# A change to a kernel

A Trainium2 kernel in Tile for eight cores. Each change is traced through the code before it is run; then its result is given, and at the end why.

## The inputs

From the reference program:

~~~python
kernel_name = 'mk_adj_preln_d2_adj_r2_bf4812'
~~~

The reference program's inputs, by name, type and shape, before any split over the cores:

~~~text
x: bfloat16 [8192, 128]
adj: bfloat16 [8192, 8192]
L0_gnn_h: bfloat16 [8192, 128]
L1_gnn_W_msg: bfloat16 [128, 128]
L1_gnn_b_msg: bfloat16 [128]
L1_gnn_W_ih: bfloat16 [384, 128]
L1_gnn_W_hh: bfloat16 [384, 128]
L1_gnn_b_ih: bfloat16 [384]
L1_gnn_b_hh: bfloat16 [384]
~~~

## The kernel

This version passes the check below.

~~~python
from concourse import mybir
import concourse.bass as bass
BF = mybir.dt.bfloat16
F32 = mybir.dt.float32
ACT = mybir.ActivationFunctionType
ALU = mybir.AluOpType
ENG = mybir.EngineType
CORES = ("core_a", "core_b", "hbm")
def input_shard_spec():
    return {"adj": (CORES, None), "x": (CORES, None), "L0_gnn_h": (CORES, None)}
def kernel(tc, ins, outs):
    nc = tc.nc
    adj, x, h = ins["adj"], ins["x"], ins["L0_gnn_h"]
    out = outs[0]
    def rows(ap):
        return ap.rearrange("(p t) f -> p (t f)", t=8)
    adj_v = adj.rearrange("(m b e) (R q k) -> b R e q m k", m=128, b=4, e=2, R=8, q=4)
    out_v = out.rearrange("(R p b e) f -> b p R (e f)", R=8, p=128, b=4, e=2)
    with (
        tc.sbuf_pool(name="big", bufs=1) as big,
        tc.sbuf_pool(name="land", bufs=5) as land,
        tc.sbuf_pool(name="const", bufs=1) as cp,
        tc.sbuf_pool(name="work", bufs=2) as wp,
        tc.sbuf_pool(name="gates", bufs=1) as gp,
        tc.psum_pool(name="psl1", bufs=1) as psl1,
        tc.psum_pool(name="psl0", bufs=2) as psl0,
        tc.psum_pool(name="psg", bufs=2) as psg,
        tc.psum_pool(name="pst", bufs=2) as pst,
    ):
        T = [big.tile([128, 32, 256], F32, name=f"T{b}") for b in range(4)]
        H0 = [big.tile([128, 8, 512], BF, name=f"H0_{k}") for k in range(2)]
        H1 = [big.tile([128, 8, 256], BF, name=f"H1_{b}") for b in range(4)]
        Y = [H0[b // 2][:, :, (b % 2) * 256 : (b % 2) * 256 + 256] for b in range(4)]
        xo = cp.tile([128, 8, 128], BF, name="xo")
        nc.sync.dma_start(out=xo[:].rearrange("p t f -> p (t f)"), in_=rows(x))
        ho = cp.tile([128, 8, 128], BF, name="ho")
        eps = cp.tile([128, 4], F32, name="eps")
        mhalf = cp.tile([128, 4], F32, name="mhalf")
        warm = cp.tile([128, 1], F32, name="warm")
        nc.gpsimd.memset(mhalf[:], -0.5)
        def rstd_of(mv, n):
            rs = wp.tile([128, n], F32, name=f"rs{n}")
            nc.gpsimd.tensor_scalar_add(out=rs[:], in0=mv[:, :, 1], scalar1=1e-5)
            rp = wp.tile([128, n], F32, name=f"rp{n}")
            nc.gpsimd.tensor_tensor(out=rp[:], in0=rs[:], in1=mhalf[:, 0:n], op=ALU.pow)
            nm = wp.tile([128, n], F32, name=f"nm{n}")
            nc.gpsimd.tensor_mul(out=nm[:], in0=mv[:, :, 0], in1=rp[:])
            nn = wp.tile([128, n], F32, name=f"nn{n}")
            nc.gpsimd.tensor_scalar_mul(out=nn[:], in0=nm[:], scalar1=-1.0)
            return rp, nn
        def stats(src, n):
            st = wp.tile([128, n, 6], F32, name=f"st{n}")
            mv = wp.tile([128, n, 2], F32, name=f"mv{n}")
            for t in range(n):
                nc.vector.bn_stats(out=st[:, t, :], in_=src[:, t, :])
            for t in range(n):
                nc.vector.bn_aggr(out=mv[:, t, :], in_=st[:, t, :])
            return mv
        h0 = cp.tile([128, 8, 128], BF, name="h0")
        with (
            tc.collective(
                replica_groups=[list(range(8))], shared_outs=[t[:] for t in H0 + H1], sems=10
            ) as cc,
            tc.manual_schedule(engines={ENG.PE, ENG.DVE, ENG.Activation, ENG.Pool}),
        ):
            def gather(k, dst, src):
                n = cc.remote_dma_broadcast_einops(dst, src, remote_sem=cc.sems[k], repeat="R p c -> S p R c")
                cc.wait_inc(cc.sems[k], n, acquire=[dst])
            nc.vector.memset(warm[:], 0.0)
            nc.scalar.activation(warm[:], warm[:], ACT.Sigmoid)
            mvs = [stats(xo[:, 4 * k : 4 * k + 4, :], 4) for k in range(2)]
            for k in range(2):
                rp, nn = rstd_of(mvs[k], 4)
                hk = h0[:, 4 * k : 4 * k + 4, :]
                for t in range(4):
                    nc.vector.tensor_scalar(
                        out=hk[:, t, :], in0=xo[:, 4 * k + t, :], scalar1=rp[:, t : t + 1], scalar2=nn[:, t : t + 1],
                        op0=ALU.mult, op1=ALU.add,
                    )
                nc.vector.tensor_scalar_max(out=hk, in0=hk, scalar1=0.0)
                gather(k, H0[k][:], hk.rearrange("p t f -> p (t f)"))
            wn = cp.tile([128, 7, 128], BF, name="wn")
            bmsg = cp.tile([128, 1], BF, name="bmsg")
            bmsgf = cp.tile([128, 1], F32, name="bmsgf")
            bb = cp.tile([128, 512], BF, name="bb")
            ones = cp.tile([128, 128], BF, name="ones")
            wt = cp.tile([128, 8, 128], BF, name="wt")
            idf = cp.tile([128, 128], F32, name="idf")
            idb = cp.tile([128, 128], BF, name="idb")
            nc.gpsimd.memset(idf[:], 0.0)
            nc.gpsimd.affine_select(
                out=idf[:], in_=idf[:], compare_op=ALU.not_equal, fill=1.0, base=0,
                pattern=[[-1, 128]], channel_multiplier=1,
            )
            nc.gpsimd.memset(bb[:], 0.0)
            nc.gpsimd.memset(ones[:], 0.0)
            nc.gpsimd.memset(ones[0:2, :], 1.0)
            nc.gpsimd.memset(wt[:, 4, :], 0.0)
            nc.gpsimd.dma_start(out=ho[:].rearrange("p t f -> p (t f)"), in_=rows(h))
            nc.gpsimd.dma_start(out=wn[:, 0, :], in_=ins["L1_gnn_W_msg"][:, :])
            nc.gpsimd.dma_start(out=wn[:, 1:4, :], in_=ins["L1_gnn_W_ih"].rearrange("(t p) f -> p t f", p=128))
            nc.gpsimd.dma_start(out=wn[:, 4:7, :], in_=ins["L1_gnn_W_hh"].rearrange("(t p) f -> p t f", p=128))
            nc.gpsimd.dma_start(out=bmsg[:], in_=ins["L1_gnn_b_msg"].rearrange("(p o) -> p o", o=1))
            b_ih = ins["L1_gnn_b_ih"].rearrange("(o p) -> o p", o=1)
            b_hh = ins["L1_gnn_b_hh"].rearrange("(o p) -> o p", o=1)
            nc.gpsimd.dma_start(out=bb[0:1, 0:384], in_=b_ih)
            nc.gpsimd.dma_start(out=bb[1:2, 0:256], in_=b_hh[:, 0:256])
            nc.gpsimd.dma_start(out=bb[1:2, 384:512], in_=b_hh[:, 256:384])
            wihT = wt[:, 1:5, :].rearrange("p t f -> p (t f)")
            whhT = wt[:, 5:8, :].rearrange("p t f -> p (t f)")
            def weight_transposes():
                for t in range(7):
                    tp = pst.tile([128, 256], F32, name="tp")
                    tpb = tp[:].bitcast(BF)[:, 0:128]
                    nc.tensor.transpose(tpb, wn[:, t, :], idb[:])
                    nc.scalar.copy(out=wt[:, t if t < 4 else t + 1, :], in_=tpb)
                nc.scalar.copy(out=bmsgf[:], in_=bmsg[:])
            base = cp.tile([128, 8, 128], F32, name="base")
            x1 = base
            h1 = cp.tile([128, 8, 128], BF, name="h1")
            h1T = cp.tile([128, 8, 128], BF, name="h1T")
            acc1t = [psl1.tile([128, 512], F32, name=f"acc1_{b}") for b in range(2)]
            acc1 = [acc1t[b % 2][:, (b // 2) * 256 : (b // 2) * 256 + 256] for b in range(4)]
            def adjT(b, R, c, e):
                return T[b][:, 4 * R + c, :].bitcast(BF).rearrange("p (i e) -> p i e", e=2)[:, :, e]
            def load(b, R):
                for e in range(2):
                    A = land.tile([128, 4, 256], BF, name="A")
                    nc.sync.dma_start(out=A[:], in_=adj_v[b, R, e])
                    nc.vector.transpose(
                        out=T[b][:, 4 * R : 4 * R + 4, 128 * e : 128 * e + 128].rearrange("p c (r s) -> p s c r", s=4),
                        in_=A[:].rearrange("p s k -> p (s k)").bitcast(F32).rearrange("p (s r c) -> p s c r", s=4, c=4),
                    )
            def l0_mm(b, R, acc):
                for t in range(8):
                    nc.tensor.matmul(
                        acc[:], lhsT=H0[t // 4][:, R, (t % 4) * 128 : (t % 4) * 128 + 128], rhs=adjT(b, R, t // 2, t % 2),
                        start=(R == 0 and t == 0), stop=(R == 7 and t == 7),
                    )
            def post_copy(b, acc):
                agg = wp.tile([128, 256], F32, name="agg")
                nc.scalar.activation(agg[:], acc[:], ACT.Copy, scale=0.9)
                return agg
            def post_rest(b, agg):
                tp = pst.tile([128, 256], F32, name="tp")
                for e in range(2):
                    nc.tensor.transpose(tp[:, e * 128 : e * 128 + 128], agg[:, e * 128 : e * 128 + 128], idf[:])
                xb = x1[:, 2 * b : 2 * b + 2, :]
                nc.vector.tensor_add(
                    out=xb, in0=base[:, 2 * b : 2 * b + 2, :], in1=tp[:].rearrange("p (t f) -> p t f", t=2)
                )
                hb = h1[:, 2 * b : 2 * b + 2, :]
                rp, nn = rstd_of(stats(xb, 2), 2)
                for t in range(2):
                    nc.scalar.activation(hb[:, t, :], xb[:, t, :], ACT.Relu, bias=nn[:, t : t + 1], scale=rp[:, t : t + 1])
                gather(2 + b, H1[b][:], hb.rearrange("p t f -> p (t f)"))
            def h1_transposes(b):
                tp = pst.tile([128, 256], F32, name="tp")
                tpb = tp[:].bitcast(BF)[:, 0:256]
                for e in range(2):
                    nc.tensor.transpose(tpb[:, e * 128 : e * 128 + 128], h1[:, 2 * b + e, :], idb[:])
                nc.scalar.copy(out=h1T[:, 2 * b : 2 * b + 2, :].rearrange("p t f -> p (t f)"), in_=tpb)
            seen = [0] * 4
            def l1_mm(c, b):
                for R in range(8):
                    for e in range(2):
                        nc.tensor.matmul(
                            acc1[b], lhsT=H1[c][:, R, e * 128 : e * 128 + 128], rhs=adjT(b, R, c, e),
                            start=(seen[b] == 0 and b < 2), stop=(seen[b] == 63), skip_group_check=True,
                        )
                        seen[b] += 1
            def gru_pre(b):
                gs = []
                for e in range(2):
                    g = psg.tile([128, 512], F32, name="g")
                    hT = h1T[:, 2 * b + e, :]
                    nc.tensor.matmul(g[:], lhsT=ones[:], rhs=bb[:], start=True, stop=False)
                    nc.tensor.matmul(g[:, 0:256], lhsT=hT, rhs=whhT[:, 0:256], start=False, stop=False, skip_group_check=True)
                    nc.tensor.matmul(g[:, 384:512], lhsT=hT, rhs=whhT[:, 256:384], start=False, stop=False, skip_group_check=True)
                    gs.append(g)
                return gs
            def l1_agg(b):
                aggb = wp.tile([128, 256], BF, name="aggb")
                nc.scalar.copy(out=aggb[:], in_=acc1[b])
                return aggb
            def l1_msg(b, aggb):
                mp = pst.tile([128, 256], F32, name="tp")
                nc.tensor.matmul(mp[:], lhsT=wt[:, 0, :], rhs=aggb[:], start=True, stop=True)
                msg = wp.tile([128, 256], BF, name="msg")
                nc.scalar.activation(msg[:], mp[:], ACT.Relu, bias=bmsgf[:])
                return msg
            def l1_gates(b, gs, msg):
                for e in range(2):
                    nc.tensor.matmul(gs[e][:], lhsT=msg[:, e * 128 : e * 128 + 128], rhs=wihT, start=False, stop=True)
                yb = wp.tile([128, 2, 128], BF, name="yb")
                rz, zc, w2, n2, nn, p1 = [
                    [gp.tile([128, w], F32, name=f"{nm}{e}") for e in range(2)]
                    for nm, w in (("rz", 256), ("zc", 128), ("w2", 128), ("n2", 128), ("nn", 128), ("p1", 128))
                ]
                for e in range(2):
                    nc.scalar.activation(rz[e][:], gs[e][:, 0:256], ACT.Sigmoid)
                    nc.vector.tensor_mul(out=n2[e][:], in0=rz[e][:, 0:128], in1=gs[e][:, 384:512])
                    nc.vector.tensor_add(out=n2[e][:], in0=n2[e][:], in1=gs[e][:, 256:384])
                for e in range(2):
                    nc.scalar.activation(nn[e][:], n2[e][:], ACT.Tanh)
                for e in range(2):
                    t = 2 * b + e
                    nc.vector.tensor_scalar(out=zc[e][:], in0=rz[e][:, 128:256], scalar1=-1.0, scalar2=1.0, op0=ALU.mult, op1=ALU.add)
                    nc.vector.tensor_mul(out=w2[e][:], in0=rz[e][:, 128:256], in1=h1[:, t, :])
                    nc.vector.tensor_add(out=w2[e][:], in0=w2[e][:], in1=x1[:, t, :])
                for e in range(2):
                    nc.vector.tensor_mul(out=p1[e][:], in0=nn[e][:], in1=zc[e][:])
                    nc.vector.tensor_add(out=yb[:, e, :], in0=p1[e][:], in1=w2[e][:])
                gather(6 + b, Y[b], yb[:].rearrange("p t f -> p (t f)"))
                nc.sync.dma_start(out=out_v[b], in_=Y[b])
            ahead = [(b, R) for b in range(4) for R in range(8)]
            def load_next(n=1):
                for _ in range(n):
                    if ahead:
                        load(*ahead.pop(0))
            fill = {17: [(0, 0)], 20: [(0, 1)], 25: [(1, 0)], 28: [(1, 1)]}
            done = [c for v in fill.values() for c in v]
            load_next(4)
            nc.vector.tensor_copy(out=idb[:], in_=idf[:])
            load_next(4)
            nc.vector.scalar_tensor_tensor(out=base[:], in0=ho[:], scalar=0.1, in1=xo[:], op0=ALU.mult, op1=ALU.add)
            agg = None
            for k in range(32):
                b, R = divmod(k, 8)
                if R == 0:
                    acc = psl0.tile([128, 256], F32, name="acc0")
                lead = {0: 10, 1: 9}.get(b, 9)
                while ahead and 32 - len(ahead) < min(32, k + (3 if b == 0 else 2)):
                    load_next()
                l0_mm(b, R, acc)
                if b > 0 and R == 0:
                    post_rest(b - 1, agg)
                if b == 1 and R == 2:
                    weight_transposes()
                if b > 0 and R == 4:
                    h1_transposes(b - 1)
                for cb in fill.get(k, []):
                    l1_mm(*cb)
                if R == 7:
                    agg = post_copy(b, acc)
            todo = [(c, b) for b in range(4) for c in range(3) if (c, b) not in done]
            l1_mm(*todo.pop(0))
            post_rest(3, agg)
            early = [cb for cb in todo if cb[0] < 2]
            for cb in early[:3]:
                l1_mm(*cb)
                todo.remove(cb)
            h1_transposes(3)
            pend = None
            for b in range(4):
                for cb in [cb for cb in todo if cb[1] == b]:
                    l1_mm(*cb)
                    todo.remove(cb)
                    if pend:
                        l1_gates(*pend)
                        pend = None
                if b == 0:
                    for cb in [cb for cb in todo if cb[1] == 3][:2]:
                        l1_mm(*cb)
                        todo.remove(cb)
                if pend:
                    l1_gates(*pend)
                    pend = None
                gs = gru_pre(b)
                l1_mm(3, b)
                aggb = l1_agg(b)
                nxt = [cb for cb in todo if cb[1] == b + 1]
                if nxt:
                    l1_mm(*nxt[0])
                    todo.remove(nxt[0])
                msg = l1_msg(b, aggb)
                pend = (b, gs, msg)
            l1_gates(*pend)
~~~

## The check

Each version is built for the chip and then run in the instruction-level simulator with its race detector on. The run must end, and the outputs must be finite and agree with the reference within bounds. A version can fail by a data race, a semaphore race, a deadlock, NaN or inf, wrong values, a read of memory that it has not written, or a refusal by the build. The simulator fills memory that was never written with NaN and refuses most reads of bytes that still belong to an earlier tile. Tile gives a tile its slot at its first write; tiles of one tag take their slots in the order in which the code first writes them, while other ready work may be reordered; a deadlock over slots is found when the kernel is built.

## Change 1, to the kernel above

~~~diff
--- before.py
+++ after.py
@@ -24,7 +24,7 @@
         tc.sbuf_pool(name="gates", bufs=1) as gp,
         tc.psum_pool(name="psl1", bufs=1) as psl1,
         tc.psum_pool(name="psl0", bufs=2) as psl0,
-        tc.psum_pool(name="psg", bufs=2) as psg,
+        tc.psum_pool(name="psg", bufs=1) as psg,
         tc.psum_pool(name="pst", bufs=2) as pst,
     ):
         T = [big.tile([128, 32, 256], F32, name=f"T{b}") for b in range(4)]
@@ -32,22 +32,15 @@
         H1 = [big.tile([128, 8, 256], BF, name=f"H1_{b}") for b in range(4)]
         Y = [H0[b // 2][:, :, (b % 2) * 256 : (b % 2) * 256 + 256] for b in range(4)]
         xo = cp.tile([128, 8, 128], BF, name="xo")
-        nc.sync.dma_start(out=xo[:].rearrange("p t f -> p (t f)"), in_=rows(x))
+        x_rows = rows(x)
+        for k in range(2):
+            nc.sync.dma_start(
+                out=xo[:, 4 * k : 4 * k + 4, :].rearrange("p t f -> p (t f)"), in_=x_rows[:, 512 * k : 512 * k + 512]
+            )
         ho = cp.tile([128, 8, 128], BF, name="ho")
-        eps = cp.tile([128, 4], F32, name="eps")
-        mhalf = cp.tile([128, 4], F32, name="mhalf")
+        h0 = cp.tile([128, 8, 128], BF, name="h0")
+        eps = cp.tile([128, 1], F32, name="eps")
         warm = cp.tile([128, 1], F32, name="warm")
-        nc.gpsimd.memset(mhalf[:], -0.5)
-        def rstd_of(mv, n):
-            rs = wp.tile([128, n], F32, name=f"rs{n}")
-            nc.gpsimd.tensor_scalar_add(out=rs[:], in0=mv[:, :, 1], scalar1=1e-5)
-            rp = wp.tile([128, n], F32, name=f"rp{n}")
-            nc.gpsimd.tensor_tensor(out=rp[:], in0=rs[:], in1=mhalf[:, 0:n], op=ALU.pow)
-            nm = wp.tile([128, n], F32, name=f"nm{n}")
-            nc.gpsimd.tensor_mul(out=nm[:], in0=mv[:, :, 0], in1=rp[:])
-            nn = wp.tile([128, n], F32, name=f"nn{n}")
-            nc.gpsimd.tensor_scalar_mul(out=nn[:], in0=nm[:], scalar1=-1.0)
-            return rp, nn
         def stats(src, n):
             st = wp.tile([128, n, 6], F32, name=f"st{n}")
             mv = wp.tile([128, n, 2], F32, name=f"mv{n}")
@@ -56,7 +49,6 @@
             for t in range(n):
                 nc.vector.bn_aggr(out=mv[:, t, :], in_=st[:, t, :])
             return mv
-        h0 = cp.tile([128, 8, 128], BF, name="h0")
         with (
             tc.collective(
                 replica_groups=[list(range(8))], shared_outs=[t[:] for t in H0 + H1], sems=10
@@ -66,25 +58,51 @@
             def gather(k, dst, src):
                 n = cc.remote_dma_broadcast_einops(dst, src, remote_sem=cc.sems[k], repeat="R p c -> S p R c")
                 cc.wait_inc(cc.sems[k], n, acquire=[dst])
-            nc.vector.memset(warm[:], 0.0)
+            def load(b, R):
+                for e in range(2):
+                    if (b, R) in EXTRA:
+                        A = EXTRA[b, R][e]
+                    else:
+                        A = land.tile([128, 4, 256], BF, name="A")[:]
+                    nc.sync.dma_start(out=A, in_=adj_v[b, R, e])
+                    yield
+                    nc.vector.transpose(
+                        out=T[b][:, 4 * R : 4 * R + 4, 128 * e : 128 * e + 128].rearrange("p c (r s) -> p s c r", s=4),
+                        in_=A.rearrange("p s k -> p (s k)").bitcast(F32).rearrange("p (s r c) -> p s c r", s=4, c=4),
+                    )
+            EXTRA = {(0, R): [H1[2 + R].rearrange("p (h s) k -> p h s k", h=2)[:, e] for e in range(2)] for R in range(2)}
+            nc.vector.memset(eps[:], 1e-5)
+            nc.vector.memset(warm[:], 1.0)
+            nc.scalar.activation(warm[:], warm[:], ACT.Sqrt)
+            mvs, rss = [], []
+            for k in range(2):
+                mvs.append(stats(xo[:, 4 * k : 4 * k + 4, :], 4))
+                sd = wp.tile([128, 4], F32, name="sd")
+                nc.scalar.activation(sd[:], mvs[k][:, :, 1], ACT.Sqrt, bias=eps[:])
+                rs = wp.tile([128, 4], F32, name="rs4")
+                rss.append((sd, rs))
+            nc.vector.reciprocal(out=rss[0][1][:], in_=rss[0][0][:])
+            for t in range(4):
+                nc.vector.tensor_scalar(
+                    out=h0[:, t, :], in0=xo[:, t, :], scalar1=mvs[0][:, t, 0:1], scalar2=rss[0][1][:, t : t + 1],
+                    op0=ALU.subtract, op1=ALU.mult,
+                )
+            nc.vector.tensor_scalar_max(out=h0[:, 0:4, :], in0=h0[:, 0:4, :], scalar1=0.0)
+            gather(0, H0[0][:], h0[:, 0:4, :].rearrange("p t f -> p (t f)"))
+            nc.vector.reciprocal(out=rss[1][1][:], in_=rss[1][0][:])
+            nn4 = wp.tile([128, 4], F32, name="nn4")
+            nc.vector.scalar_tensor_tensor(
+                out=nn4[:], in0=mvs[1][:, :, 0], scalar=-1.0, in1=rss[1][1][:], op0=ALU.mult, op1=ALU.mult
+            )
+            for t in range(4):
+                nc.scalar.activation(
+                    h0[:, 4 + t, :], xo[:, 4 + t, :], ACT.Relu, bias=nn4[:, t : t + 1], scale=rss[1][1][:, t : t + 1]
+                )
+            gather(1, H0[1][:], h0[:, 4:8, :].rearrange("p t f -> p (t f)"))
             nc.scalar.activation(warm[:], warm[:], ACT.Sigmoid)
-            mvs = [stats(xo[:, 4 * k : 4 * k + 4, :], 4) for k in range(2)]
-            for k in range(2):
-                rp, nn = rstd_of(mvs[k], 4)
-                hk = h0[:, 4 * k : 4 * k + 4, :]
-                for t in range(4):
-                    nc.vector.tensor_scalar(
-                        out=hk[:, t, :], in0=xo[:, 4 * k + t, :], scalar1=rp[:, t : t + 1], scalar2=nn[:, t : t + 1],
-                        op0=ALU.mult, op1=ALU.add,
-                    )
-                nc.vector.tensor_scalar_max(out=hk, in0=hk, scalar1=0.0)
-                gather(k, H0[k][:], hk.rearrange("p t f -> p (t f)"))
-            wn = cp.tile([128, 7, 128], BF, name="wn")
-            bmsg = cp.tile([128, 1], BF, name="bmsg")
-            bmsgf = cp.tile([128, 1], F32, name="bmsgf")
-            bb = cp.tile([128, 512], BF, name="bb")
-            ones = cp.tile([128, 128], BF, name="ones")
+            wn = cp.tile([128, 8, 128], BF, name="wn")
             wt = cp.tile([128, 8, 128], BF, name="wt")
+            bias = cp.tile([128, 4], F32, name="bias")
             idf = cp.tile([128, 128], F32, name="idf")
             idb = cp.tile([128, 128], BF, name="idb")
             nc.gpsimd.memset(idf[:], 0.0)
@@ -92,29 +110,30 @@
                 out=idf[:], in_=idf[:], compare_op=ALU.not_equal, fill=1.0, base=0,
                 pattern=[[-1, 128]], channel_multiplier=1,
             )
-            nc.gpsimd.memset(bb[:], 0.0)
-            nc.gpsimd.memset(ones[:], 0.0)
-            nc.gpsimd.memset(ones[0:2, :], 1.0)
-            nc.gpsimd.memset(wt[:, 4, :], 0.0)
+            nc.gpsimd.memset(wn[:, 7, :], 0.0)
             nc.gpsimd.dma_start(out=ho[:].rearrange("p t f -> p (t f)"), in_=rows(h))
             nc.gpsimd.dma_start(out=wn[:, 0, :], in_=ins["L1_gnn_W_msg"][:, :])
             nc.gpsimd.dma_start(out=wn[:, 1:4, :], in_=ins["L1_gnn_W_ih"].rearrange("(t p) f -> p t f", p=128))
             nc.gpsimd.dma_start(out=wn[:, 4:7, :], in_=ins["L1_gnn_W_hh"].rearrange("(t p) f -> p t f", p=128))
-            nc.gpsimd.dma_start(out=bmsg[:], in_=ins["L1_gnn_b_msg"].rearrange("(p o) -> p o", o=1))
-            b_ih = ins["L1_gnn_b_ih"].rearrange("(o p) -> o p", o=1)
-            b_hh = ins["L1_gnn_b_hh"].rearrange("(o p) -> o p", o=1)
-            nc.gpsimd.dma_start(out=bb[0:1, 0:384], in_=b_ih)
-            nc.gpsimd.dma_start(out=bb[1:2, 0:256], in_=b_hh[:, 0:256])
-            nc.gpsimd.dma_start(out=bb[1:2, 384:512], in_=b_hh[:, 256:384])
-            wihT = wt[:, 1:5, :].rearrange("p t f -> p (t f)")
-            whhT = wt[:, 5:8, :].rearrange("p t f -> p (t f)")
+            nc.gpsimd.dma_start(out=wn[0:3, 7, :], in_=ins["L1_gnn_b_ih"].rearrange("(o p) -> o p", o=3))
+            nc.gpsimd.dma_start(out=wn[3:6, 7, :], in_=ins["L1_gnn_b_hh"].rearrange("(o p) -> o p", o=3))
+            nc.gpsimd.dma_start(out=wn[6:7, 7, :], in_=ins["L1_gnn_b_msg"].rearrange("(o p) -> o p", o=1))
+            wmT = wt[:, 0, :]
+            wihT = [wt[:, 1 + i, :] for i in range(3)]
+            whhT = [wt[:, 4 + i, :] for i in range(3)]
+            bcol = cp.tile([128, 7], F32, name="bcol")
+            b_r, b_z = bias[:, 0:1], bias[:, 1:2]
+            b_in, b_hn, b_msg = bcol[:, 2:3], bcol[:, 5:6], bcol[:, 6:7]
             def weight_transposes():
-                for t in range(7):
+                for t in range(8):
                     tp = pst.tile([128, 256], F32, name="tp")
                     tpb = tp[:].bitcast(BF)[:, 0:128]
                     nc.tensor.transpose(tpb, wn[:, t, :], idb[:])
-                    nc.scalar.copy(out=wt[:, t if t < 4 else t + 1, :], in_=tpb)
-                nc.scalar.copy(out=bmsgf[:], in_=bmsg[:])
+                    if t < 7:
+                        nc.scalar.copy(out=wt[:, t, :], in_=tpb)
+                    else:
+                        nc.scalar.copy(out=bcol[:], in_=tpb[:, 0:7])
+                nc.gpsimd.tensor_add(out=bias[:, 0:2], in0=bcol[:, 0:2], in1=bcol[:, 3:5])
             base = cp.tile([128, 8, 128], F32, name="base")
             x1 = base
             h1 = cp.tile([128, 8, 128], BF, name="h1")
@@ -122,38 +141,36 @@
             acc1t = [psl1.tile([128, 512], F32, name=f"acc1_{b}") for b in range(2)]
             acc1 = [acc1t[b % 2][:, (b // 2) * 256 : (b // 2) * 256 + 256] for b in range(4)]
             def adjT(b, R, c, e):
-                return T[b][:, 4 * R + c, :].bitcast(BF).rearrange("p (i e) -> p i e", e=2)[:, :, e]
-            def load(b, R):
-                for e in range(2):
-                    A = land.tile([128, 4, 256], BF, name="A")
-                    nc.sync.dma_start(out=A[:], in_=adj_v[b, R, e])
-                    nc.vector.transpose(
-                        out=T[b][:, 4 * R : 4 * R + 4, 128 * e : 128 * e + 128].rearrange("p c (r s) -> p s c r", s=4),
-                        in_=A[:].rearrange("p s k -> p (s k)").bitcast(F32).rearrange("p (s r c) -> p s c r", s=4, c=4),
+                return T[b][:, 4 * R + c, :].bitcast(BF).rearrange("p (i e)->p i e", e=2)[:, :, e]
+            def l0_mm(b, R, acc, ts=range(8)):
+                for t in ts:
+                    a = adjT(b, R, t // 2, t % 2)
+                    for e in range(2):
+                        nc.tensor.matmul(
+                            acc[:, e * 128 : e * 128 + 128], lhsT=a[:, e * 128 : e * 128 + 128],
+                            rhs=H0[t // 4][:, R, (t % 4) * 128 : (t % 4) * 128 + 128],
+                            start=(R == 0 and t == 0 and e == 0), stop=(R == 7 and t == 7), skip_group_check=True,
+                        )
+            mhalf = cp.tile([128, 4], F32, name="mhalf")
+            nc.gpsimd.memset(mhalf[:], -0.5)
+            def post(b, acc):
+                xb = x1[:, 2 * b : 2 * b + 2, :]
+                nc.vector.scalar_tensor_tensor(
+                    out=xb, in0=acc[:, 0:256].rearrange("p (t f) -> p t f", t=2), scalar=0.9, in1=xb, op0=ALU.mult, op1=ALU.add
+                )
+                mv = stats(xb, 2)
+                rp = wp.tile([128, 2], F32, name="rp")
+                nc.gpsimd.tensor_scalar(
+                    out=rp[:], in0=mv[:, :, 1], scalar1=1e-5, scalar2=-0.5, op0=ALU.add, op1=ALU.pow
+                )
+                nn = wp.tile([128, 2], F32, name="nn2")
+                nc.gpsimd.tensor_mul(out=nn[:], in0=mv[:, :, 0], in1=rp[:])
+                nc.gpsimd.tensor_scalar_mul(out=nn[:], in0=nn[:], scalar1=-1.0)
+                for t in range(2):
+                    nc.scalar.activation(
+                        h1[:, 2 * b + t, :], xb[:, t, :], ACT.Relu, bias=nn[:, t : t + 1], scale=rp[:, t : t + 1]
                     )
-            def l0_mm(b, R, acc):
-                for t in range(8):
-                    nc.tensor.matmul(
-                        acc[:], lhsT=H0[t // 4][:, R, (t % 4) * 128 : (t % 4) * 128 + 128], rhs=adjT(b, R, t // 2, t % 2),
-                        start=(R == 0 and t == 0), stop=(R == 7 and t == 7),
-                    )
-            def post_copy(b, acc):
-                agg = wp.tile([128, 256], F32, name="agg")
-                nc.scalar.activation(agg[:], acc[:], ACT.Copy, scale=0.9)
-                return agg
-            def post_rest(b, agg):
-                tp = pst.tile([128, 256], F32, name="tp")
-                for e in range(2):
-                    nc.tensor.transpose(tp[:, e * 128 : e * 128 + 128], agg[:, e * 128 : e * 128 + 128], idf[:])
-                xb = x1[:, 2 * b : 2 * b + 2, :]
-                nc.vector.tensor_add(
-                    out=xb, in0=base[:, 2 * b : 2 * b + 2, :], in1=tp[:].rearrange("p (t f) -> p t f", t=2)
-                )
-                hb = h1[:, 2 * b : 2 * b + 2, :]
-                rp, nn = rstd_of(stats(xb, 2), 2)
-                for t in range(2):
-                    nc.scalar.activation(hb[:, t, :], xb[:, t, :], ACT.Relu, bias=nn[:, t : t + 1], scale=rp[:, t : t + 1])
-                gather(2 + b, H1[b][:], hb.rearrange("p t f -> p (t f)"))
+                gather(2 + b, H1[b][:], h1[:, 2 * b : 2 * b + 2, :].rearrange("p t f -> p (t f)"))
             def h1_transposes(b):
                 tp = pst.tile([128, 256], F32, name="tp")
                 tpb = tp[:].bitcast(BF)[:, 0:256]
@@ -161,118 +178,144 @@
                     nc.tensor.transpose(tpb[:, e * 128 : e * 128 + 128], h1[:, 2 * b + e, :], idb[:])
                 nc.scalar.copy(out=h1T[:, 2 * b : 2 * b + 2, :].rearrange("p t f -> p (t f)"), in_=tpb)
             seen = [0] * 4
-            def l1_mm(c, b):
-                for R in range(8):
+            def l1_mm(c, b, q):
+                for R in (2 * q, 2 * q + 1):
                     for e in range(2):
                         nc.tensor.matmul(
                             acc1[b], lhsT=H1[c][:, R, e * 128 : e * 128 + 128], rhs=adjT(b, R, c, e),
-                            start=(seen[b] == 0 and b < 2), stop=(seen[b] == 63), skip_group_check=True,
+                            start=(seen[b] + seen[(b + 2) % 4] == 0), stop=(seen[b] == 63), skip_group_check=True,
                         )
                         seen[b] += 1
             def gru_pre(b):
-                gs = []
-                for e in range(2):
-                    g = psg.tile([128, 512], F32, name="g")
-                    hT = h1T[:, 2 * b + e, :]
-                    nc.tensor.matmul(g[:], lhsT=ones[:], rhs=bb[:], start=True, stop=False)
-                    nc.tensor.matmul(g[:, 0:256], lhsT=hT, rhs=whhT[:, 0:256], start=False, stop=False, skip_group_check=True)
-                    nc.tensor.matmul(g[:, 384:512], lhsT=hT, rhs=whhT[:, 256:384], start=False, stop=False, skip_group_check=True)
-                    gs.append(g)
-                return gs
+                if b % 2 == 0:
+                    ga = psg.tile([128, 512], F32, name="ga")
+                    gb = psg.tile([128, 512], F32, name="gb")
+                else:
+                    ga = psl0.tile([128, 512], F32, name="acc0")
+                    gb = psl0.tile([128, 512], F32, name="acc0")
+                hT = h1T[:, 2 * b : 2 * b + 2, :].rearrange("p t f -> p (t f)")
+                g = [ga[:, 0:256], ga[:, 256:512], gb[:, 0:256], gb[:, 256:512]]
+                nc.tensor.matmul(g[0], lhsT=whhT[0], rhs=hT, start=True, stop=False, skip_group_check=True)
+                nc.tensor.matmul(g[1], lhsT=whhT[1], rhs=hT, start=False, stop=False, skip_group_check=True)
+                nc.tensor.matmul(g[3], lhsT=whhT[2], rhs=hT, start=True, stop=True, skip_group_check=True)
+                return g, hT
             def l1_agg(b):
                 aggb = wp.tile([128, 256], BF, name="aggb")
                 nc.scalar.copy(out=aggb[:], in_=acc1[b])
                 return aggb
             def l1_msg(b, aggb):
                 mp = pst.tile([128, 256], F32, name="tp")
-                nc.tensor.matmul(mp[:], lhsT=wt[:, 0, :], rhs=aggb[:], start=True, stop=True)
+                nc.tensor.matmul(mp[:], lhsT=wmT, rhs=aggb[:], start=True, stop=True)
                 msg = wp.tile([128, 256], BF, name="msg")
-                nc.scalar.activation(msg[:], mp[:], ACT.Relu, bias=bmsgf[:])
+                nc.scalar.activation(msg[:], mp[:], ACT.Relu, bias=b_msg)
                 return msg
-            def l1_gates(b, gs, msg):
-                for e in range(2):
-                    nc.tensor.matmul(gs[e][:], lhsT=msg[:, e * 128 : e * 128 + 128], rhs=wihT, start=False, stop=True)
+            def l1_gates(b, g, hT, msg):
+                for i in range(3):
+                    nc.tensor.matmul(g[i], lhsT=wihT[i], rhs=msg[:], start=False, stop=True, skip_group_check=True)
+                r, z, zc, zh, n2, nn, p1 = [
+                    gp.tile([128, 256], dt, name=nm)
+                    for nm, dt in (
+                        ("gr", F32), ("gz", F32), ("gzc", F32), ("gzh", BF), ("gn2", F32), ("gnn", F32), ("gp1", BF)
+                    )
+                ]
+                nc.scalar.activation(r[:], g[0], ACT.Sigmoid, bias=b_r)
+                nc.vector.scalar_tensor_tensor(out=n2[:], in0=g[3], scalar=b_hn, in1=r[:], op0=ALU.add, op1=ALU.mult)
+                nc.scalar.activation(z[:], g[1], ACT.Sigmoid, bias=b_z)
+                nc.vector.tensor_add(out=n2[:], in0=n2[:], in1=g[2])
+                nc.scalar.activation(nn[:], n2[:], ACT.Tanh, bias=b_in)
+                nc.vector.tensor_scalar(out=zc[:], in0=z[:], scalar1=-1.0, scalar2=1.0, op0=ALU.mult, op1=ALU.add)
+                nc.vector.tensor_mul(out=zh[:], in0=z[:], in1=hT)
+                nc.vector.tensor_mul(out=p1[:], in0=nn[:], in1=zc[:])
+                return zh, p1
+            def l1_out(b, zh, p1):
+                tp = pst.tile([128, 256], F32, name="tp")
+                for i, s in enumerate((zh, p1)):
+                    for e in range(2):
+                        nc.tensor.matmul(
+                            tp[:, e * 128 : e * 128 + 128], lhsT=s[:, e * 128 : e * 128 + 128], rhs=idb[:],
+                            start=(i == 0 and e == 0), stop=(i == 1), skip_group_check=True,
+                        )
                 yb = wp.tile([128, 2, 128], BF, name="yb")
-                rz, zc, w2, n2, nn, p1 = [
-                    [gp.tile([128, w], F32, name=f"{nm}{e}") for e in range(2)]
-                    for nm, w in (("rz", 256), ("zc", 128), ("w2", 128), ("n2", 128), ("nn", 128), ("p1", 128))
-                ]
-                for e in range(2):
-                    nc.scalar.activation(rz[e][:], gs[e][:, 0:256], ACT.Sigmoid)
-                    nc.vector.tensor_mul(out=n2[e][:], in0=rz[e][:, 0:128], in1=gs[e][:, 384:512])
-                    nc.vector.tensor_add(out=n2[e][:], in0=n2[e][:], in1=gs[e][:, 256:384])
-                for e in range(2):
-                    nc.scalar.activation(nn[e][:], n2[e][:], ACT.Tanh)
-                for e in range(2):
-                    t = 2 * b + e
-                    nc.vector.tensor_scalar(out=zc[e][:], in0=rz[e][:, 128:256], scalar1=-1.0, scalar2=1.0, op0=ALU.mult, op1=ALU.add)
-                    nc.vector.tensor_mul(out=w2[e][:], in0=rz[e][:, 128:256], in1=h1[:, t, :])
-                    nc.vector.tensor_add(out=w2[e][:], in0=w2[e][:], in1=x1[:, t, :])
-                for e in range(2):
-                    nc.vector.tensor_mul(out=p1[e][:], in0=nn[e][:], in1=zc[e][:])
-                    nc.vector.tensor_add(out=yb[:, e, :], in0=p1[e][:], in1=w2[e][:])
+                nc.vector.tensor_add(
+                    out=yb[:], in0=tp[:].rearrange("p (t f) -> p t f", t=2), in1=x1[:, 2 * b : 2 * b + 2, :]
+                )
                 gather(6 + b, Y[b], yb[:].rearrange("p t f -> p (t f)"))
                 nc.sync.dma_start(out=out_v[b], in_=Y[b])
-            ahead = [(b, R) for b in range(4) for R in range(8)]
-            def load_next(n=1):
-                for _ in range(n):
-                    if ahead:
-                        load(*ahead.pop(0))
-            fill = {17: [(0, 0)], 20: [(0, 1)], 25: [(1, 0)], 28: [(1, 1)]}
-            done = [c for v in fill.values() for c in v]
-            load_next(4)
+            steps = [(b, R) for b in range(4) for R in range(8)]
+            ahead = list(steps)
+            def load_to(k):
+                while ahead and 32 - len(ahead) <= k:
+                    for _ in load(*ahead.pop(0)):
+                        pass
+            LEAD = 2
+            units = [(c, b, q) for c in range(4) for b in range(4) for q in range(4)]
+            now, ready = 10.0, {}
+            arrive = lambda k: 5.0 + 6.0 + 1.62 * k + 1.5 * max(0, k // 8 - 1)
+            load_to(1)
             nc.vector.tensor_copy(out=idb[:], in_=idf[:])
-            load_next(4)
+            load_to(5)
             nc.vector.scalar_tensor_tensor(out=base[:], in0=ho[:], scalar=0.1, in1=xo[:], op0=ALU.mult, op1=ALU.add)
-            agg = None
-            for k in range(32):
-                b, R = divmod(k, 8)
+            def fill_unit():
+                for u in units:
+                    c, b, q = u
+                    if c in ready and ready[c] <= now and arrive(8 * b + 2 * q + 1) <= now and u[:2] in pos_ok(now):
+                        units.remove(u)
+                        return u
+                return None
+            def pos_ok(now):
+                return [(c, b) for c in range(3) for b in range(4)]
+            marks = {}
+            for k, (b, R) in enumerate(steps):
                 if R == 0:
-                    acc = psl0.tile([128, 256], F32, name="acc0")
-                lead = {0: 10, 1: 9}.get(b, 9)
-                while ahead and 32 - len(ahead) < min(32, k + (3 if b == 0 else 2)):
-                    load_next()
+                    acc = psl0.tile([128, 512], F32, name="acc0")
+                load_to(k + LEAD)
+                while now < arrive(k):
+                    u = fill_unit()
+                    if u is None:
+                        now = arrive(k)
+                    else:
+                        l1_mm(*u)
+                        now += 0.53
                 l0_mm(b, R, acc)
-                if b > 0 and R == 0:
-                    post_rest(b - 1, agg)
-                if b == 1 and R == 2:
+                now += 1.08
+                if R == 5 and b > 0:
+                    h1_transposes(b - 1)
+                if R == 3 and b == 1:
                     weight_transposes()
-                if b > 0 and R == 4:
-                    h1_transposes(b - 1)
-                for cb in fill.get(k, []):
-                    l1_mm(*cb)
+                    now += 0.6
                 if R == 7:
-                    agg = post_copy(b, acc)
-            todo = [(c, b) for b in range(4) for c in range(3) if (c, b) not in done]
-            l1_mm(*todo.pop(0))
-            post_rest(3, agg)
-            early = [cb for cb in todo if cb[0] < 2]
-            for cb in early[:3]:
-                l1_mm(*cb)
-                todo.remove(cb)
+                    post(b, acc)
+                    ready[b] = now + 8.0
+            while now < ready[3]:
+                u = fill_unit()
+                if u is None:
+                    break
+                l1_mm(*u)
+                now += 0.53
+            print("left", len(units), now, ready)
             h1_transposes(3)
-            pend = None
+            rest = [u for u in units if u[0] < 3]
+            def l1_block(b, qs=range(4)):
+                for u in [u for u in rest if u[1] == b]:
+                    l1_mm(*u)
+                    rest.remove(u)
+                for q in qs:
+                    l1_mm(3, b, q)
+            st = {}
+            l1_block(0)
+            pre = {0: gru_pre(0)}
+            agg = l1_agg(0)
             for b in range(4):
-                for cb in [cb for cb in todo if cb[1] == b]:
-                    l1_mm(*cb)
-                    todo.remove(cb)
-                    if pend:
-                        l1_gates(*pend)
-                        pend = None
-                if b == 0:
-                    for cb in [cb for cb in todo if cb[1] == 3][:2]:
-                        l1_mm(*cb)
-                        todo.remove(cb)
-                if pend:
-                    l1_gates(*pend)
-                    pend = None
-                gs = gru_pre(b)
-                l1_mm(3, b)
-                aggb = l1_agg(b)
-                nxt = [cb for cb in todo if cb[1] == b + 1]
-                if nxt:
-                    l1_mm(*nxt[0])
-                    todo.remove(nxt[0])
-                msg = l1_msg(b, aggb)
-                pend = (b, gs, msg)
-            l1_gates(*pend)
+                if b < 3:
+                    l1_block(b + 1, (0, 1))
+                msg = l1_msg(b, agg)
+                if b < 3:
+                    l1_block(b + 1, (2,))
+                if b > 0:
+                    l1_out(b - 1, *st[b - 1])
+                st[b] = l1_gates(b, *pre[b], msg)
+                if b < 3:
+                    l1_block(b + 1, (3,))
+                    agg = l1_agg(b + 1)
+                    pre[b + 1] = gru_pre(b + 1)
+            l1_out(3, *st[3])
~~~

### Trace

1. The diff, hunk by hunk.
   - `psg` goes from bufs=2 to bufs=1.
   - `x` loads in two column halves. `rstd_of` goes, `h0` moves up, `eps` shrinks to `[128, 1]`.
   - The prologue uses ACT Sqrt plus reciprocal (tags `sd`, `rs4`, `nn4`). `load` becomes a generator, and `EXTRA` lands rows (0,0) and (0,1) in `H1[2]` and `H1[3]`.
   - Biases become row 7 of `wn`, and after a transpose columns of `bcol` and `bias`.
   - `l0_mm` swaps operands; `post` replaces copy plus transposes; `mhalf` is only memset.
   - `l1_mm` works in quarters with a new start rule. Gates are feature-major; `gru_pre` uses `ga`/`gb` or two `acc0` tiles; `l1_out` transposes back through `idb`.
   - The main loop is scheduled by a `now`/`arrive` model.

2. PSUM space. `psl1` has 2 names × 1 bank = 2; `psl0` has tag `acc0` × 2 = 2; `psg` has `ga`, `gb` × 1 = 2; `pst` has 2. The total is 8 banks of 2 KiB. SBUF: `bb`, `ones` and the 1 KiB `agg` pair go, and the gates shrink, so the sum falls.

3. Prologue. `mvs` holds two `mv4` tiles with bufs=2, as do `sd` and `rs4`; none is requested a third time. `scalar1=mvs[0][:, t, 0:1]` and `scalar2=rss[0][1][:, t : t + 1]` are both fp32, so the shared dtype for pointer scalars holds. (x−mean)·rs then max 0 is the old value. The second half is Relu(rs·x + nn4) with nn4 = −mean·rs. `eps` is memset to 1e-5 before the first `bias=eps[:]`. Nothing unwritten is read.

4. `EXTRA`. Shape: `H1[2 + R]` is `[128, 8, 256]`; `"p (h s) k -> p h s k", h=2` then `[:, e]` gives `[128, 4, 256]`, contiguous 2 KiB per partition, as the land tile. The loads for (0,0) and (0,1) use it; all others use `land`.

5. Can another core's `gather(4, H1[2])` overwrite this core's landed rows before the DVE transpose has read them? The local dependency tracker does not order a remote write, so a cross-core chain is needed. On core j: transposes of (0,0), (0,1) → `l0_mm(0, ...)` → `post(0)` → `gather(2, H1[0])`. On core i, an `l1_mm(0, ...)` reads `H1[0]`, so it waits for sems[2] with every core's share. If core i issues such a matmul before k=23, the chain closes through the PE, because the Trainium skill's TensorE page says matmuls start and complete in program order, and `post(2)` depends on the later l0 matmuls.

6. Run of the model. arrive(0)=11.0; each early trip leaves now = arrive+1.08. At k=7 arrive=22.34, now=23.42, ready[0]=31.42. At k=11 the weight transposes make now=28.82+1.08+0.6=30.50. At k=12 arrive is 30.44, so no fill, and now=31.58. At k=13 arrive=32.06 > 31.58 and ready[0] ≤ now, so `(0, 0, 0)` is issued. That is ten steps before k=23. Core i's `gather(4)` and `gather(5)` therefore follow core j's reads. The suspicion closes at `ready[c] <= now` with k=13.

7. Fill units against loads. A unit needs `arrive(8 * b + 2 * q + 1) <= now` while now < arrive(k), and arrive grows with k, so its rows have index below k; `load_to(k + LEAD)` has emitted them. `ready[c]` is set just after `post(c)` issues the gather. `pos_ok` forbids c=3, so those 16 units are run only by `l1_block`.

8. Count for each `acc1[b]`: 16 units (4 c × 4 q) × 4 matmuls = 64; `stop` at seen 63. Leftovers with c<3 go in the first `l1_block(b)`, quarters of c=3 as (0,1), (2), (3), or all for b=0. Each runs once.

9. Start flags. `seen[b] + seen[(b + 2) % 4] == 0` is true for the first matmul in a bank only. It clears the bits of the whole bank; the partner half finds them clear and overwrites. `l0_mm` starts at R=0, t=0, e=0 only; e=1 overwrites on cleared bits, later trips add. `ga`: g[0] starts, g[1] overwrites. `gb`: g[3] starts, and g[2] is first written in `l1_gates` with start=False on clear bits, hence overwrite. `l1_out` follows the same pattern. No live sum loses its bits.

10. `l0_mm` orientation. Out = adjT.T @ H0 gives [node, feature], one 128-column block per e, which is what the old transposes of `agg` produced. `post` computes 0.9·acc + xb in place; `x1 = base`, and `base` is written after `load_to(5)`, before step 7. DVE takes one PSUM tensor and one SBUF tensor. GpSimd's `tensor_scalar` with add and pow reads only `mv` in SBUF. The passing kernel used pow on that engine through `tensor_tensor`; the Trainium skill does not say more of the immediate form. Math: (var+1e-5)^−0.5, unchanged.

11. Biases. Rows 0–2 of `wn[:, 7, :]` are b_ih, 3–5 b_hh, 6 b_msg; the zero memset precedes the DMAs on the same bytes. `bcol` columns: 0,1,2 = ir, iz, in; 3,4,5 = hr, hz, hn; 6 = msg. `bias[:, 0:2]` = columns 0:2 + 3:5. b_in is column 2, b_hn column 5. All are written at k=11, before any gate. `wt` slots 1–3 are ih, 4–6 hh, matching `wihT` and `whhT`.

12. Gates. g[i] is `wihT[i].T @ msg`, [gate, node]; hT is [feature, node]. n2 = (g3+b_hn)·r + g2, tanh with b_in; zh = z·h, p1 = n·(1−z). `l1_out` sums zh and p1 through the identity and adds `x1`: z·h + n(1−z) + x1, as before. bf16 zh and p1 add rounding of the order of the bf16 output.

13. Slots. `gzh` and `gp1` have one slot: `l1_out(b - 1, ...)` is emitted before `l1_gates(b, ...)`, so readers precede the next writer on every queue. `gru_pre(2)` follows `l1_gates(0)`; `gru_pre(3)` takes the `acc0` pair after `l1_gates(1)`; `gru_pre(1)` takes it after `post(2)` and `post(3)`. `tp` tiles are each drained by ACT or DVE work that needs no later PE work. No cycle appears. DVE transposes ahead of `post` need only DMA data, and T is written once.

14. `Y` over `H0`: a remote `gather(6)` follows that core's `l1_mm(3, 0, ...)`, which needs every core's `gather(5)` after `post(3)`, hence after all reads of `H0`. Semaphores 0–9 are each used once.

15. Weighing. No fault was met. The riskiest new access is the landing in `H1[2]` and `H1[3]`, which remote cores later write; it is closed by the c=0 unit at k=13 ahead of `post(2)`. Left over are the GpSimd pow form and builder behaviour around local writes of shared outputs. The forecast is a pass.

Verdict before the run: it passes the check (chance of passing: 82 in 100).

### Result

The version was refused by the build.

~~~text
AssertionError: tensor_scalar on nc.gpsimd: op0=add and op1=pow must each be one of bypass, add, subtract, mult, max, min, is_equal, is_gt, is_ge, is_le, is_lt, the Pool engine's TENSOR_SCALAR op set (neuron-cc: NCC_IXCG966 "Instruction engine check failed (Pool)"; a bit-vector op pair is a Vector-engine-only form there, NCC_IBIR766). not_equal and the bit-vector ops run on nc.vector.tensor_scalar; divide, pow, mod and abs_max on neither engine's tensor_scalar
~~~

## Trying a fix

The build refuses a `tensor_scalar` on `nc.gpsimd` with `op0=add` and `op1=pow`, because `pow` is outside the Pool engine's set for that instruction. The only such call is in `post`, where change 1 folds the epsilon and the power into one `nc.gpsimd.tensor_scalar`. Steps 10 and 15 of the trace left this form open without finding it at fault. The message says that `pow` is on neither engine's `tensor_scalar`, so a move to `nc.vector` would not help. The repair has to give (var + 1e-5)^-0.5 through allowed forms. The passing kernel did it with `tensor_scalar_add` and a Pool `tensor_tensor` against `mhalf`. Change 1 still allocates and fills `mhalf` before `post` is called, so the pair fits there without another table or engine. No other `ALU.pow` remains.

~~~diff
--- before.py
+++ after.py
@@ -161,7 +161,7 @@
                 mv = stats(xb, 2)
                 rp = wp.tile([128, 2], F32, name="rp")
-                nc.gpsimd.tensor_scalar(
-                    out=rp[:], in0=mv[:, :, 1], scalar1=1e-5, scalar2=-0.5, op0=ALU.add, op1=ALU.pow
-                )
+                rs = wp.tile([128, 2], F32, name="rs2")
+                nc.gpsimd.tensor_scalar_add(out=rs[:], in0=mv[:, :, 1], scalar1=1e-5)
+                nc.gpsimd.tensor_tensor(out=rp[:], in0=rs[:], in1=mhalf[:, 0:2], op=ALU.pow)
                 nn = wp.tile([128, 2], F32, name="nn2")
                 nc.gpsimd.tensor_mul(out=nn[:], in0=mv[:, :, 0], in1=rp[:])
~~~

Both replacement forms stood in the passing kernel on the same engine, with the same kinds of operand, and `mhalf` holds -0.5 in all four columns. The new tag `rs2` adds two slots of 8 payload bytes per partition, and each tile has one reader. The refusal came in the first `post`, so everything traced later is untested by the builder: the quarter-wise `l1_mm`, the `acc0` gate pair and the landings in `H1`. These look sound, which leaves a moderate risk. Chance of passing: 82 in 100.

The patched version passed the check.

The run confirms that the builder takes the split form and that the rest of change 1 passes with it; nothing was run on a chip. The patch cures the fault for the check. It gives up only the fused form, at one more Pool instruction in each `post`. The forecast counts "the landings in `H1`" as traced later, but `load_to(1)` emits them before the first `post`; what had not been tested was their scheduling and run.

## Why change 1 failed

The deciding rule comes from the message: an op is allowed per instruction form, and each op of a Pool `tensor_scalar` must be on that form's list. Before change 1, `rstd_of` kept to it by adding 1e-5 in `tensor_scalar_add` and taking the power in `tensor_tensor`, with -0.5 as the tensor `mhalf`. The first use of the fused form is emitted at k = 7, by `post(0, acc)`.

On a chip. The build refuses this version, so no program exists and nothing reaches a chip.

The trace in hindsight. Step 10 reached the deciding instruction and stopped short of the question. It wrote that GpSimd's `tensor_scalar` "with add and pow reads only `mv` in SBUF", which settles memory access but not whether the op is allowed. It then set the old kernel's `tensor_tensor` pow, a different instruction, beside it and left the immediate form open; step 15 listed it as left over and still forecast a pass.

The printed diff gave a warning: change 1 adds `nc.gpsimd.memset(mhalf[:], -0.5)` just before `post`, yet nothing in the changed version reads `mhalf`. The tensor operand that the earlier power needed had been replaced by `scalar2=-0.5`. That is a sign of a changed form, not proof of the rule, which the message states.

A recount of the k = 13 schedule in step 6, the 64 matmuls per accumulator in step 8 and the eight PSUM banks in step 2 agrees with the trace, and the patched version passed with all three unchanged.

To carry over. When a change puts an op into a `tensor_scalar`, alone or fused with another, check each op against that instruction's op set on its engine; a power accepted in Pool `tensor_tensor` does not show that Pool `tensor_scalar` accepts it.
